# Cross-attention phase: re-staged software pipeline over five engines, with the context load and its transposes split off as stages of their own

A Trainium2 kernel in raw Bass, reviewed for correctness before it was run.

## The reference

~~~python
import numpy as np
import jax
import jax.numpy as jnp
def _softmax(x, axis=-1):
    return jax.nn.softmax(x, axis=axis)
def _gelu(x):
    return jax.nn.gelu(x, approximate=True)
def _silu(x):
    return jax.nn.silu(x)
def _sigmoid(x):
    return jax.nn.sigmoid(x)
def _layernorm(x, axis=-1, eps=1e-05):
    m = jnp.mean(x, axis=axis, keepdims=True)
    v = jnp.var(x, axis=axis, keepdims=True)
    return (x - m) / jnp.sqrt(v + eps)
def _scatter_add(tgt, idx, src, axis=0):
    return tgt.at[idx].add(src)
def _segment_sum(src, seg, n):
    return jax.ops.segment_sum(src, seg, n)
kernel_name = 'mk_decoder_preln_d1_seqx_r4_562931'
def setup_inputs(seed: int=0):
    np.random.seed(seed)
    _w = jnp.asarray
    def _rec_inputs():
        import jax
        import jax.numpy as jnp
        _rk = jax.random.key(seed)
        x = -0.0003929 + 0.9999 * jax.random.normal(jax.random.fold_in(_rk, 1), (16, 256, 256), jnp.float32)
        _lenS = 256 - jax.random.randint(jax.random.fold_in(_rk, 7), (16,), 0, max(1, 256 // 4) + 1, jnp.int32)
        _lenS2 = 256 - jax.random.randint(jax.random.fold_in(_rk, 8), (16,), 0, max(1, 256 // 4) + 1, jnp.int32)
        _ctx_512P = jax.random.normal(jax.random.fold_in(_rk, 11), (16, 16, 128), jnp.float32)
        _ctx_512c = jax.random.dirichlet(jax.random.fold_in(_rk, 511), 0.3 * jnp.ones((16,), jnp.float32), (16, 256))
        _ctx_512t = jnp.einsum('bsk,bkd->bsd', _ctx_512c, _ctx_512P)
        _ctx_512t = _ctx_512t * jax.lax.rsqrt(jnp.mean(jnp.square(_ctx_512t)) + 1e-12) * 0.953939
        ctx_512 = 4.13588e-05 + 0.999923 * (_ctx_512t + 0.3 * jax.random.normal(jax.random.fold_in(_rk, 611), (16, 256, 128), jnp.float32))
        return (x, ctx_512)
    x, ctx_512 = _rec_inputs()
    def _L0_attn_setup():
        import jax, jax.numpy as jnp
        import numpy as np
        EPS = float(np.finfo(np.float32).eps)
        B, S, F_, E, H = (8, 1024, 256, 256, 16)
        HD = E // H
        LAYER = 1
        LAMBDA_INIT = 0.8 - 0.6 * float(np.exp(-0.3 * (LAYER - 1)))
        SCALE = 1.0 / float(np.sqrt(E // 2))
        def _rms(x, g):
            return x * jax.lax.rsqrt(jnp.mean(x * x, axis=-1, keepdims=True) + EPS) * g
        key = jax.random.key(seed)
        ks = jax.random.split(key, 7)
        x = jax.random.normal(ks[0], (B, S, F_), jnp.float32)
        s = 0.02
        Wq = jax.random.normal(ks[1], (E, F_), jnp.float32) * s
        Wk = jax.random.normal(ks[2], (E, F_), jnp.float32) * s
        Wv = jax.random.normal(ks[3], (E, F_), jnp.float32) * s
        W1 = jax.random.normal(ks[4], (E, E), jnp.float32) * s
        W2 = jax.random.normal(ks[5], (E, E), jnp.float32) * s
        lambda_params = jnp.full((4,), 0.8, jnp.float32)
        g1 = jnp.ones((F_,), jnp.float32)
        g2 = jnp.ones((HD,), jnp.float32)
        g3 = jnp.ones((E,), jnp.float32)
        return dict(x=x, Wq=Wq, Wk=Wk, Wv=Wv, lambda_params=lambda_params, g1=g1, g2=g2, g3=g3, W1=W1, W2=W2)
    _L0_attn_all = _L0_attn_setup()
    _L0_attn_in = {k: v for k, v in _L0_attn_all.items() if k in ('Wq', 'Wk', 'Wv', 'lambda_params', 'g1', 'g2', 'g3', 'W1', 'W2')}
    del _L0_attn_all
    def _L0_xattn_setup():
        import jax, jax.numpy as jnp
        import numpy as np
        B, LQ, LK = (8, 512, 512)
        QD, KD, VD = (256, 128, 128)
        key = jax.random.key(seed)
        ks = jax.random.split(key, 9)
        s = 0.02
        return {'query': jax.random.normal(ks[0], (B, LQ, QD), jnp.float32), 'key': jax.random.normal(ks[1], (B, LK, KD), jnp.float32), 'value': jax.random.normal(ks[2], (B, LK, VD), jnp.float32), 'Wq': jax.random.normal(ks[3], (QD, QD), jnp.float32) * s, 'bq': jnp.zeros((QD,), jnp.float32), 'Wk': jax.random.normal(ks[4], (KD, QD), jnp.float32) * s, 'bk': jnp.zeros((QD,), jnp.float32), 'Wv': jax.random.normal(ks[5], (VD, QD), jnp.float32) * s, 'bv': jnp.zeros((QD,), jnp.float32)}
    _L0_xattn_all = _L0_xattn_setup()
    _L0_xattn_in = {k: v for k, v in _L0_xattn_all.items() if k in ('Wq', 'bq', 'Wk', 'bk', 'Wv', 'bv')}
    del _L0_xattn_all
    def _L0_ffn_setup():
        import jax, jax.numpy as jnp
        import numpy as np
        B, S, D_MODEL, D_FF, E, R, TOP_K = (4, 512, 256, 1024, 8, 16, 2)
        key = jax.random.key(seed)
        ks = jax.random.split(key, 9)
        sd = 1.0 / np.sqrt(D_MODEL)
        return {'hidden_states': jax.random.normal(ks[0], (B, S, D_MODEL), jnp.float32), 'wi': jax.random.normal(ks[1], (D_FF, D_MODEL), jnp.float32) * sd, 'bi': jax.random.normal(ks[2], (D_FF,), jnp.float32) * 0.01, 'wo': jax.random.normal(ks[3], (D_MODEL, D_FF), jnp.float32) * (1.0 / np.sqrt(D_FF)), 'bo': jax.random.normal(ks[4], (D_MODEL,), jnp.float32) * 0.01, 'lora_A': jax.random.normal(ks[5], (E, R, D_MODEL), jnp.float32) * sd, 'lora_B': jax.random.normal(ks[6], (E, D_FF, R), jnp.float32) * 0.02, 'gate_w': jax.random.normal(ks[7], (E, D_MODEL), jnp.float32) * sd, 'gate_b': jax.random.normal(ks[8], (E,), jnp.float32) * 0.01}
    _L0_ffn_all = _L0_ffn_setup()
    _L0_ffn_in = {k: v for k, v in _L0_ffn_all.items() if k in ('wi', 'bi', 'wo', 'bo', 'lora_A', 'lora_B', 'gate_w', 'gate_b')}
    del _L0_ffn_all
    return {'x': x, 'ctx_512': ctx_512, 'L0_attn_Wq': _L0_attn_in['Wq'], 'L0_attn_Wk': _L0_attn_in['Wk'], 'L0_attn_Wv': _L0_attn_in['Wv'], 'L0_attn_lambda_params': _L0_attn_in['lambda_params'], 'L0_attn_g1': _L0_attn_in['g1'], 'L0_attn_g2': _L0_attn_in['g2'], 'L0_attn_g3': _L0_attn_in['g3'], 'L0_attn_W1': _L0_attn_in['W1'], 'L0_attn_W2': _L0_attn_in['W2'], 'L0_xattn_Wq': _L0_xattn_in['Wq'], 'L0_xattn_bq': _L0_xattn_in['bq'], 'L0_xattn_Wk': _L0_xattn_in['Wk'], 'L0_xattn_bk': _L0_xattn_in['bk'], 'L0_xattn_Wv': _L0_xattn_in['Wv'], 'L0_xattn_bv': _L0_xattn_in['bv'], 'L0_ffn_wi': _L0_ffn_in['wi'], 'L0_ffn_bi': _L0_ffn_in['bi'], 'L0_ffn_wo': _L0_ffn_in['wo'], 'L0_ffn_bo': _L0_ffn_in['bo'], 'L0_ffn_lora_A': _L0_ffn_in['lora_A'], 'L0_ffn_lora_B': _L0_ffn_in['lora_B'], 'L0_ffn_gate_w': _L0_ffn_in['gate_w'], 'L0_ffn_gate_b': _L0_ffn_in['gate_b']}
def reference(x, ctx_512, L0_attn_Wq, L0_attn_Wk, L0_attn_Wv, L0_attn_lambda_params, L0_attn_g1, L0_attn_g2, L0_attn_g3, L0_attn_W1, L0_attn_W2, L0_xattn_Wq, L0_xattn_bq, L0_xattn_Wk, L0_xattn_bk, L0_xattn_Wv, L0_xattn_bv, L0_ffn_wi, L0_ffn_bi, L0_ffn_wo, L0_ffn_bo, L0_ffn_lora_A, L0_ffn_lora_B, L0_ffn_gate_w, L0_ffn_gate_b):
    import jax
    import jax.numpy as jnp
    def _L0_attn_ref(x, Wq, Wk, Wv, lambda_params, g1, g2, g3, W1, W2):
        import jax, jax.numpy as jnp
        import numpy as np
        EPS = float(np.finfo(np.float32).eps)
        B, S, F_, E, H = (8, 1024, 256, 256, 16)
        HD = E // H
        LAYER = 1
        LAMBDA_INIT = 0.8 - 0.6 * float(np.exp(-0.3 * (LAYER - 1)))
        SCALE = 1.0 / float(np.sqrt(E // 2))
        def _rms(x, g):
            return x * jax.lax.rsqrt(jnp.mean(x * x, axis=-1, keepdims=True) + EPS) * g
        b, s_len, _ = x.shape
        xn = _rms(x, g1)
        Q = jnp.einsum('bsf,ef->bse', xn, Wq).reshape(b, s_len, H, HD)
        K = jnp.einsum('bsf,ef->bse', xn, Wk).reshape(b, s_len, H, HD)
        V = jnp.einsum('bsf,ef->bse', xn, Wv).reshape(b, s_len, H, HD)
        pQ = jax.nn.elu(Q)
        pK = jax.nn.elu(K)
        Q1, Q2 = jnp.split(pQ, 2, axis=-1)
        K1, K2 = jnp.split(pK, 2, axis=-1)
        kv1 = jnp.einsum('bshe,bshd->bsed', K1, V) * SCALE
        kv2 = jnp.einsum('bshe,bshd->bsed', K2, V) * SCALE
        w1 = jnp.einsum('bshe,bsed->bshd', Q1, kv1)
        w2 = jnp.einsum('bshe,bsed->bshd', Q2, kv2)
        lmb = jnp.exp(lambda_params[0] * lambda_params[1]) - jnp.exp(lambda_params[2] * lambda_params[3]) + LAMBDA_INIT
        attn = w1 - lmb * w2
        attn = (1.0 - LAMBDA_INIT) * _rms(attn, g2)
        attn = attn.reshape(b, s_len, E)
        attn = _rms(attn, g3) + attn
        h = jax.nn.gelu(jnp.einsum('bse,fe->bsf', attn, W1), approximate=False)
        out = jnp.einsum('bsf,ef->bse', h, W2) + attn
        return out
    def _L0_xattn_ref(query, key, value, Wq, bq, Wk, bk, Wv, bv):
        import jax, jax.numpy as jnp
        import numpy as np
        B, LQ, LK = (8, 512, 512)
        QD, KD, VD = (256, 128, 128)
        q = jnp.einsum('bld,de->ble', query, Wq) + bq
        k = jnp.einsum('bld,de->ble', key, Wk) + bk
        v = jnp.einsum('bld,de->ble', value, Wv) + bv
        scores = jnp.einsum('bqe,bke->bqk', q, k)
        attn = jax.nn.softmax(scores, axis=-1)
        out = jnp.einsum('bqk,bke->bqe', attn, v)
        return out
    def _L0_ffn_ref(hidden_states, wi, bi, wo, bo, lora_A, lora_B, gate_w, gate_b):
        import jax, jax.numpy as jnp
        import numpy as np
        B, S, D_MODEL, D_FF, E, R, TOP_K = (4, 512, 256, 1024, 8, 16, 2)
        logits = jnp.einsum('bsd,ed->bse', hidden_states, gate_w) + gate_b
        scores = jax.nn.softmax(logits, axis=-1)
        top_v, top_i = jax.lax.top_k(scores, TOP_K)
        val_sum = top_v.sum(axis=-1)
        out = jnp.zeros_like(hidden_states)
        for e in range(E):
            count = (top_i == e).sum(axis=-1).astype(hidden_states.dtype)
            gate = count * val_sum
            inter = jnp.einsum('bsd,fd->bsf', hidden_states, wi) + bi + jnp.einsum('bsr,fr->bsf', jnp.einsum('bsd,rd->bsr', hidden_states, lora_A[e]), lora_B[e])
            h = jax.nn.relu(inter)
            expert_out = jnp.einsum('bsf,df->bsd', h, wo) + bo
            out = out + gate[..., None] * expert_out
        return out
    x = x + _L0_attn_ref(_layernorm(x, axis=-1), L0_attn_Wq, L0_attn_Wk, L0_attn_Wv, L0_attn_lambda_params, L0_attn_g1, L0_attn_g2, L0_attn_g3, L0_attn_W1, L0_attn_W2)
    x = x + _L0_xattn_ref(_layernorm(x, axis=-1), ctx_512, ctx_512, L0_xattn_Wq, L0_xattn_bq, L0_xattn_Wk, L0_xattn_bk, L0_xattn_Wv, L0_xattn_bv)
    x = x + _L0_ffn_ref(_layernorm(x, axis=-1), L0_ffn_wi, L0_ffn_bi, L0_ffn_wo, L0_ffn_bo, L0_ffn_lora_A, L0_ffn_lora_B, L0_ffn_gate_w, L0_ffn_gate_b)
    return x
_drawn_inputs = setup_inputs
def setup_inputs(seed=0):
    import zlib
    import numpy as np
    out = dict(_drawn_inputs(seed))
    spreads = {'L0_attn_lambda_params': (0.800000011920929, 0.2),
     'L0_attn_g1': (1.0, 0.2),
     'L0_attn_g2': (1.0, 0.2),
     'L0_attn_g3': (1.0, 0.2),
     'L0_xattn_bq': (0.0, 0.8),
     'L0_xattn_bk': (0.0, 0.8),
     'L0_xattn_bv': (0.0, 0.1)}
    factors = {'L0_ffn_bi': 8.0,
     'L0_ffn_bo': 8.0,
     'L0_ffn_lora_A': 2.816,
     'L0_ffn_lora_B': 2.797,
     'L0_ffn_gate_b': 8.0}
    for name, (base, spread) in spreads.items():
        noise = np.random.default_rng([zlib.crc32(name.encode()), seed]).standard_normal(out[name].shape)
        drawn = base * np.exp(spread * noise) if base else spread * noise
        out[name] = jnp.asarray(drawn.astype(out[name].dtype))
    for name, factor in factors.items():
        out[name] = (out[name] * factor).astype(out[name].dtype)
    return out
~~~

## The kernel before

This version passed the check below.

Parts that the change does not touch are left out, as marked.

~~~python
from contextlib import ExitStack
import numpy as np
import concourse.bass as bass
from concourse import mybir
F32 = mybir.dt.float32
F32R = mybir.dt.float32r
BF16 = mybir.dt.bfloat16
ALU = mybir.AluOpType
ACT = mybir.ActivationFunctionType
AX_X = mybir.AxisListType.X
P = 128
UNITS = 16
T = 256
TT = T // P
D = 256
KD = D // P
H, HD = 16, 16
GT = P // H
GROUPS = T // GT
C = 128
FF = 1024
FT = FF // P
EX, R = 8, 16
LN_EPS = 1e-5
RMS_EPS = float(np.finfo(np.float32).eps)
LAMBDA_INIT = 0.8 - 0.6 * float(np.exp(-0.3 * (1 - 1)))
HEAD_SCALE = 1.0 / float(np.sqrt(D // 2))
SLOT_FULL = 16 * (UNITS // 2)
class Unit:
    def __init__(self, pair, offset, least):
        self.pair, self.offset = pair, offset
        self.index = 2 * pair + offset
        self.slot = offset % 2
        self.turn = pair + offset // 2
# ... lines 35 to 39 left out
def nth(u, per_unit, k, loops=0):
    return u.index * per_unit + (k + loops * UNITS * per_unit)
def landed(u, dmas=1, loops=0):
    return u.turn * (16 * dmas) + 16 * dmas + loops * SLOT_FULL * dmas
def over_units(eng, units, stages):
    last = max(lag for lag, _ in stages)
    deepest = 4 if last <= 2 else 6
# ... lines 47 to 60 left out
def decoder(nc, x, ctx_512, Wq, Wk, Wv, lam, g1, g2, g3, W1, W2,
            xWq, xbq, xWk, xbk, xWv, xbv, wi, bi, wo, bo, lora_A, lora_B, gate_w, gate_b, out):
    assert x.shape == (UNITS, T, D)
    with ExitStack() as ctx:
        names = set()
        def sb(name, shape, dt=F32, where=ctx):
            return where.enter_context(nc.sbuf_tensor(name, shape, dt))
        def sem(name):
            assert name not in names
            names.add(name)
            return ctx.enter_context(nc.semaphore(name))
        bank = [ctx.enter_context(nc.psum_tensor(f"bank{i}", [P, 512], F32)) for i in range(8)]
# ... lines 73 to 99 left out
        qkv_d = nc.dram_tensor("qkv_scratch", (3, UNITS, T, D), F32).ap()
        w_d = nc.dram_tensor("attn_scratch", (UNITS, T, D), F32).ap()
        x1_d = nc.dram_tensor("x1_scratch", (UNITS, T, D), F32).ap()
        x2_d = nc.dram_tensor("x2_scratch", (UNITS, T, D), F32).ap()
        def tiles(dram):
            return dram.rearrange("u (i p) f -> u p i f", p=P)
        x_t, x1_t, x2_t, out_t, ctx_t = map(tiles, (x, x1_d, x2_d, out, ctx_512))
        with ExitStack() as a:
            n_in = sb("n_in", [P, 2, D], F32, a)
# ... lines 109 to 144 left out
        s_foldlo = sem("fold_lo")
        ln_in = [sem(f"ln_in{i}") for i in range(2)]
        ln_stats, ln_var, ln_ved, ln_rstd = sem("ln_stats"), sem("ln_var"), sem("ln_var_eps"), sem("ln_rstd")
        ln_norm, ln_turned, ln_hi, ln_lo = sem("ln_norm"), sem("ln_turned"), sem("ln_hi"), sem("ln_lo")
# ... lines 149 to 210 left out
        with ExitStack() as a:
            c_x = sb("c_x", [P, 2, TT, D], F32, a)
            c_c = sb("c_c", [P, 2, TT, C], F32, a)
            c_st = sb("c_st", [P, 2, TT, 6], F32, a)
# ... lines 215 to 294 left out
        EARLY = len(jobs)
# ... lines 296 to 313 left out
        N_EARLY, N_SMALL, N_LATE = 9, 9, 12
        f_chain = sem("f_chain")
        s_passed = sem("waits_passed")
        def apart(eng):
            eng.sem_inc(s_passed, 1)
        def flat(ap):
# ... lines 320 to 326 left out
        def _(sp):
# ... lines 328 to 354 left out
            def load_x(u):
                if u.has(2):
                    sp.wait_ge(ln_norm, nth(u, 1, -1, 0))
                apart(sp)
                sp.dma_start(xin[:, u.slot], x_t[u.index]).then_inc(ln_in[u.slot], 16)
            def store_qkv(u):
                sp.wait_ge(a_fin, nth(u, 2 * 3, 6))
                sp.wait_ge(a_vcopy, nth(u, 1, 1))
                for s in range(3):
                    sp.dma_start(tiles(qkv_d[s])[u.index],
                                 a_out[:, u.slot, :, s * D:(s + 1) * D]).then_inc(a_stored[u.slot], 16)
            over_units(sp, UNITS, [(0, load_x), (2, store_qkv)])
            for i in range(2):
                sp.wait_ge(a_stored[i], 3 * SLOT_FULL)
            def regroup(u, s):
                return qkv_d[s, u.index].rearrange("(g t) (h e) -> t h g e", t=GT, e=HD)
            def load_kv(u):
                if u.has(2):
                    sp.wait_ge(h_part["k"][3], nth(u, 1, -1))
                    sp.wait_ge(h_part["v"][3], nth(u, 1, -1))
                apart(sp)
                for dst, s, landing in ((h_k, 1, h_kin), (h_v, 2, h_vin)):
                    sp.dma_start(dst[:, u.slot].rearrange("p (g e) -> p g e", e=HD), regroup(u, s)).then_inc(landing[u.slot], 16)
            def load_q(u):
                if u.has(2):
                    sp.wait_ge(h_part["q"][3], nth(u, 1, -1))
                apart(sp)
                sp.dma_start(h_q[:, u.slot].rearrange("p (g e) -> p g e", e=HD), regroup(u, 0)).then_inc(h_qin[u.slot], 16)
            def store_w(u):
                sp.wait_ge(h_wd, nth(u, 1, 1))
                apart(sp)
                sp.dma_start(w_d[u.index].rearrange("(g t) (h e) -> t h g e", t=GT, e=HD),
                             h_w[:, :].rearrange("p (g e) -> p g e", e=HD)).then_inc(stored[u.slot], 16)
            def spread_k(u):
                sp.wait_ge(h_part["k"][3], nth(u, 1, 1))
                if u.has(2):
                    apart(sp)
                    sp.wait_ge(h_kv, nth(u, 1, -1))
                apart(sp)
                for t in range(GT):
                    rows = slice(t * H, (t + 1) * H)
                    sp.dma_start(h_kd[rows, u.slot, :, t, :], h_kp[rows]).then_inc(h_kdd[u.slot], 16)
            sp.wait_ge(h_zeroed, 4)
            over_units(sp, UNITS, [(0, load_kv), (0, load_q), (1, spread_k), (4, store_w)])
            for i in range(2):
                sp.wait_ge(stored[i], 1 * SLOT_FULL)
            def load_w(u):
                if u.has(2):
                    sp.wait_ge(m_n1d, nth(u, 1, -1))
                apart(sp)
                sp.dma_start(m_w[:, u.slot], tiles(w_d)[u.index]).then_inc(m_win[u.slot], 16)
            def load_mx(u):
                if u.has(2):
                    sp.wait_ge(m_xad, nth(u, 1, -1))
                apart(sp)
                sp.dma_start(m_x[:, u.slot], x_t[u.index]).then_inc(m_xin[u.slot], 16)
            def store_x1(u):
                sp.wait_ge(m_yd, nth(u, 1, 1))
                apart(sp)
                sp.dma_start(x1_t[u.index], m_y[:, u.slot]).then_inc(stored[u.slot], 16)
            over_units(sp, UNITS, [(0, load_w), (2, load_mx), (4, store_x1)])
            for i in range(2):
                sp.wait_ge(stored[i], 2 * SLOT_FULL)
            def load_xc(u):
                if u.has(2):
                    sp.wait_ge(c_xbd, nth(u, 1, -1))
                    apart(sp)
                    sp.wait_ge(ln_norm, nth(u, 1, -1, 1))
                    apart(sp)
                    sp.wait_ge(c_cnlo, nth(u, 1, -1))
                    apart(sp)
                    sp.wait_ge(c_cturned, nth(u, 1, -1))
                apart(sp)
                sp.dma_start(c_x[:, u.slot], x1_t[u.index]).then_inc(ln_in[u.slot], 16)
                sp.dma_start(c_c[:, u.slot], ctx_t[u.index]).then_inc(c_cin[u.slot], 16)
            def store_x2(u):
                sp.wait_ge(c_yd, nth(u, 2, 2))
                apart(sp)
                sp.dma_start(x2_t[u.index], c_y[:, u.slot]).then_inc(stored[u.slot], 16)
            over_units(sp, UNITS, [(0, load_xc), (2, store_x2)])
            for i in range(2):
                sp.wait_ge(stored[i], 3 * SLOT_FULL)
            sp.dma_start(borow[:, :], bo.rearrange("(a n) -> a n", a=1).broadcast_to([P, D])).then_inc(s_w["small"], 16)
            def load_x2(u):
                if u.has(2):
                    sp.wait_ge(ln_norm, nth(u, 1, -1, 2))
                    apart(sp)
                    sp.wait_ge(f_xbd, nth(u, 1, -1))
                apart(sp)
                sp.dma_start(f_x[:, u.slot], x2_t[u.index]).then_inc(ln_in[u.slot], 16)
            def store_out(u):
                sp.wait_ge(f_yd, nth(u, 2, 2))
                apart(sp)
                sp.dma_start(out_t[u.index], f_y[:, u.slot]).then_inc(stored[u.slot], 16)
            over_units(sp, UNITS, [(0, load_x2), (4, store_out)])
            for i in range(2):
                sp.wait_ge(stored[i], 4 * SLOT_FULL)
        def product(pe, acc, left, right, first=True, last=True, skip=False):
            for n, (a, b) in enumerate(((1, 0), (0, 1), (0, 0))):
                ins = pe.matmul(acc, left(a), right(b), start=first and n == 0, stop=last and n == 2,
                                skip_group_check=skip)
            return ins
        @block.tensor
        def _(pe):
            pe.wait_ge(s_const, 1)
            pe.wait_ge(s_w["early"], 16 * N_EARLY)
# ... lines 461 to 501 left out
            def project(u):
# ... lines 503 to 519 left out
                ins.then_inc(a_v, 1)
            over_units(pe, UNITS, [(2, project), (1, turn_x)])
            pe.wait_ge(a_elud, 2 * UNITS)
            pe.wait_ge(a_vcopy, UNITS)
            PAIRS = [(2, 0), (0, 2), (1, 1), (1, 0), (0, 1), (0, 0)]
# ... lines 525 to 538 left out
            def heads_out(u):
# ... lines 540 to 543 left out
                grouped(bank[2 + u.slot], h_qd[:, u.slot], h_mp[:, u.slot]).then_inc(h_out, 1)
            over_units(pe, UNITS, [(2, heads_kv), (3, heads_out)])
            pe.wait_ge(h_wd, UNITS)
            def turn_attn(u):
                pe.wait_ge(m_a2d, nth(u, 1, 1))
                if u.has(2):
                    pe.wait_ge(m_lo, nth(u, 1, -1))
                turn(bank[u.slot], m_a2[:, u.slot]).then_inc(m_turned, 1)
            def hidden(u):
                pe.wait_ge(m_lo, nth(u, 1, 1))
                if u.has(2):
                    pe.wait_ge(m_gelu, nth(u, 1, -1))
                for f in range(KD):
                    for k in range(KD):
                        ins = product(pe, bank[2 + u.slot][:, f * T:(f + 1) * T],
                                      lambda p: w1T[p][:, k, f * P:(f + 1) * P],
                                      lambda p: m_aT[u.slot][p][:, k, :], k == 0, k == KD - 1)
                ins.then_inc(m_h, 1)
            def mixed(u):
                pe.wait_ge(m_glo, nth(u, 1, 1))
                if u.has(2):
                    pe.wait_ge(m_yd, nth(u, 1, -1))
                for i in range(TT):
                    for k in range(KD):
                        ins = product(pe, bank[4 + u.slot][:, i * D:(i + 1) * D],
                                      lambda p: m_hT[u.slot][p][:, k, i * P:(i + 1) * P],
                                      lambda p: w2T[p][:, k, :], k == 0, k == KD - 1)
                ins.then_inc(m_o, 1)
            over_units(pe, UNITS, [(4, hidden), (3, turn_attn), (4, mixed)])
            pe.wait_ge(m_yd, UNITS)
            def turn_cx(u):
                pe.wait_ge(c_cin[u.slot], landed(u))
                if u.has(1):
                    pe.wait_ge(c_clo, nth(u, 1, 0))
                for i in range(TT):
                    ins = pe.transpose(bank[1][:, i * P:(i + 1) * P], c_c[:, u.slot, i, :], identf[:, :])
                ins.then_inc(c_cturned, 1)
                pe.wait_ge(ln_norm, nth(u, 1, 1, 1))
                if u.has(1):
                    pe.wait_ge(ln_lo, nth(u, 1, 0, 1))
                turn(bank[0], c_xn[:, u.slot]).then_inc(ln_turned, 1)
            def queries(u):
                pe.wait_ge(ln_lo, nth(u, 1, 1, 1))
                if u.has(1):
                    pe.wait_ge(c_ulo, nth(u, 1, 0))
                for k in range(KD):
                    ins = product(pe, bank[2][:, 0:T], lambda p: mT[p][:, k, :],
                                  lambda p: c_xT[u.slot][p][:, k, :], k == 0, k == KD - 1)
                ins.then_inc(c_u, 1)
            def scores(u):
                pe.wait_ge(c_ulo, nth(u, 1, 1))
                pe.wait_ge(c_clo, nth(u, 1, 1))
                if u.has(1):
                    pe.wait_ge(c_pd, nth(u, 2, 0))
                for i in range(TT):
                    ins = product(pe, bank[3][:, i * T:(i + 1) * T],
                                  lambda p: c_uT[u.slot][p][:, i * P:(i + 1) * P],
                                  lambda p: c_cT[u.slot][p][:, :])
                ins.then_inc(c_s, 1)
            def turn_p(u):
                pe.wait_ge(c_pd, nth(u, 2, 2))
                if u.has(1):
                    pe.wait_ge(c_plo, nth(u, 1, 0))
                turn(bank[4], c_p).then_inc(c_pturned, 1)
            def value(u):
                pe.wait_ge(c_plo, nth(u, 1, 1))
                pe.wait_ge(c_cnlo, nth(u, 1, 1))
                if u.has(1):
                    pe.wait_ge(c_olo, nth(u, 1, 0))
                for k in range(TT):
                    ins = product(pe, bank[5][:, 0:T], lambda p: c_ch[u.slot][p][:, k, :],
                                  lambda p: c_pT[p][:, k, :], k == 0, k == TT - 1)
                ins.then_inc(c_o, 1)
            def crossed(u):
                pe.wait_ge(c_olo, nth(u, 1, 1))
                if u.has(2):
                    pe.wait_ge(c_yd, nth(u, 2, -2))
                for i in range(TT):
                    ins = product(pe, bank[6 + u.slot][:, i * D:(i + 1) * D],
                                  lambda p: c_oT[p][:, i * P:(i + 1) * P], lambda p: xwv[p][:, :])
                ins.then_inc(c_f, 1)
            over_units(pe, UNITS, [(2, scores), (1, turn_cx), (2, turn_p), (2, value), (1, queries), (2, crossed)])
            pe.wait_ge(c_yd, 2 * UNITS)
            def turn_f(u):
                pe.wait_ge(ln_norm, nth(u, 1, 1, 2))
                if u.has(1):
                    pe.wait_ge(ln_lo, nth(u, 1, 0, 2))
                turn(bank[0], f_xn[:, u.slot]).then_inc(ln_turned, 1)
            def adapters_in(u):
                pe.wait_ge(ln_lo, nth(u, 1, 1, 2))
                if u.has(1):
                    pe.wait_ge(f_ad_, nth(u, 1, 0))
                    pe.wait_ge(f_top1, nth(u, 1, 0))
                for n, w in enumerate((gwT, laT)):
                    for k in range(KD):
                        ins = product(pe, bank[1][:, n * T:(n + 1) * T], lambda p: w[p][:, k, :],
                                      lambda p: f_xT[u.slot][p][:, k, :], k == 0, k == KD - 1)
                ins.then_inc(f_la, 1)
            def turn_logits(u):
                pe.wait_ge(f_lTd, nth(u, 1, 1))
                pe.wait_ge(f_ad_, nth(u, 1, 1))
                for i in range(TT):
                    ins = pe.transpose(bank[1][:, i * P:(i + 1) * P], f_lT[:, i * P:(i + 1) * P], identf[:, :])
                ins.then_inc(f_lturned, 1)
            def turn_masks(u):
                pe.wait_ge(f_md, nth(u, 2, 2))
                if u.has(1):
                    pe.wait_ge(f_adm, nth(u, 3, 0))
# ... lines 652 to 689 left out
            def fed(i):
# ... lines 691 to 700 left out
                return emit
            over_units(pe, UNITS, [(2, adapters_in), (3, hidden_a), (2, turn_logits), (4, fed(0)),
                                   (3, hidden_b), (2, turn_masks), (1, turn_f), (4, fed(1))])
        @block.scalar
        def _(act):
# ... lines 706 to 731 left out
            def a_exps(u):
# ... lines 733 to 743 left out
                act.activation(a_out[:, u.slot, :, 2 * D:3 * D],
                               bank[4 * u.slot + 3][:, :].rearrange("p (i d) -> p i d", i=TT),
                               ACT.Copy).then_inc(a_vcopy, 1)
            over_units(act, UNITS, [(2, a_exps), (1, a_split)])
            for i in range(2):
                act.wait_ge(a_stored[i], 3 * SLOT_FULL)
# ... lines 750 to 779 left out
            def w_copy(u):
# ... lines 781 to 783 left out
                act.activation(h_w[:, :], bank[2 + u.slot][:, :], ACT.Copy).then_inc(h_wd, 1)
            over_units(act, UNITS, [(2, q_parts), (1, kv_parts), (2, q_second), (1, kv_rest), (4, w_copy), (2, m_parts)])
            for i in range(2):
                act.wait_ge(stored[i], 1 * SLOT_FULL)
# ... lines 788 to 804 left out
            def m_gelus(u):
# ... lines 806 to 808 left out
                act.activation(m_g[:, u.slot], bank[2 + u.slot][:, :], ACT.Gelu).then_inc(m_gelu, 1)
            over_units(act, UNITS, [(4, m_gelus), (3, m_split), (2, m_squares3), (0, m_squares)])
            for i in range(2):
                act.wait_ge(stored[i], 2 * SLOT_FULL)
            def c_context(u):
                act.wait_ge(c_cturned, nth(u, 1, 1))
                if u.has(2):
                    act.wait_ge(c_s, nth(u, 1, -1))
                act.activation(c_cT[u.slot][0][:, :], bank[1][:, 0:T], ACT.Copy).then_inc(c_chi, 1)
            def c_split(u):
                act.wait_ge(ln_turned, nth(u, 1, 1, 1))
                if u.has(2):
                    act.wait_ge(c_u, nth(u, 1, -1))
                act.activation(flat(c_xT[u.slot][0][:, :, :]), bank[0][:, :], ACT.Copy).then_inc(ln_hi, 1)
            def c_exps(u):
                act.wait_ge(c_nbd, nth(u, 1, 1))
                if u.has(1):
                    act.wait_ge(c_pturned, nth(u, 1, 0))
                    act.wait_ge(c_invd, nth(u, 1, 0))
                for i in range(TT):
                    act.activation(c_p[:, i], bank[3][:, i * T:(i + 1) * T], ACT.Exp, bias=c_nb[:, i:i + 1],
                                   accum_out=c_sum[:, i:i + 1]).then_inc(c_pd, 1)
            def c_psplit(u):
                act.wait_ge(c_pturned, nth(u, 1, 1))
                if u.has(1):
                    act.wait_ge(c_o, nth(u, 1, 0))
                act.activation(flat(c_pT[0][:, :, :]), bank[4][:, :], ACT.Copy).then_inc(c_phi, 1)
            def c_osplit(u):
                act.wait_ge(c_o, nth(u, 1, 1))
                if u.has(1):
                    act.wait_ge(c_f, nth(u, 1, 0))
                act.activation(c_oT[0][:, :], bank[5][:, 0:T], ACT.Copy).then_inc(c_ohi, 1)
            over_units(act, UNITS, [(1, c_context), (2, c_exps), (1, c_split), (2, c_psplit), (2, c_osplit)])
            for i in range(2):
                act.wait_ge(stored[i], 3 * SLOT_FULL)
            def f_split(u):
                act.wait_ge(ln_turned, nth(u, 1, 1, 2))
                if u.has(2):
                    act.wait_ge(f_base, nth(u, 4, -4))
                act.activation(flat(f_xT[u.slot][0][:, :, :]), bank[0][:, :], ACT.Copy).then_inc(ln_hi, 1)
            def f_adapters(u):
                act.wait_ge(f_la, nth(u, 1, 1))
                if u.has(1):
                    act.wait_ge(f_lturned, nth(u, 1, 0))
                act.activation(f_lT[:, :], bank[1][:, 0:T], ACT.Copy).then_inc(f_lTd, 1)
                if u.has(2):
                    act.wait_ge(f_adm, nth(u, 3, -3))
                act.activation(f_a[:, u.slot], bank[1][:, T:2 * T], ACT.Copy).then_inc(f_ad_, 1)
            def f_exps(u):
                act.wait_ge(f_top1, nth(u, 1, 1))
                if u.has(1):
                    act.wait_ge(f_top2, nth(u, 1, 0))
                act.activation(flat(f_ex[:, :, :]), flat(f_sh[:, :, :]), ACT.Exp).then_inc(f_exd, 1)
            def relus(u, j, ready, out_slot, done, back):
                act.wait_ge(ready, nth(u, 4, j + 1))
                if j >= 2 or u.has(1):
                    act.wait_ge(f_hsd, nth(u, 4, j - 1))
                for c in range(2):
                    f = 2 * j + c
# ... lines 868 to 874 left out
            def relus_b(u):
# ... lines 876 to 879 left out
                relus(u, 3, f_more, f_h2, f_h2d, 0)
            over_units(act, UNITS, [(2, f_adapters), (3, relus_a), (2, f_exps), (3, relus_b), (1, f_split)])
        @block.vector
        def _(dve):
# ... lines 884 to 913 left out
            def moments(u, loops, src, st, mv):
                dve.wait_ge(ln_in[u.slot], landed(u, 1, loops))
                for i in range(TT):
                    ins = dve.bn_stats(st[:, u.slot, i, :], src[:, u.slot, i, :])
                ins.then_inc(ln_stats, 1)
                dve.wait_ge(ln_stats, nth(u, 1, 1, loops))
                apart(dve)
                for i in range(TT):
                    ins = dve.bn_aggr(mv[:, u.slot, i, :], st[:, u.slot, i, :])
# ... lines 923 to 941 left out
            def a_elus(u):
                for i in range(TT):
# ... lines 944 to 946 left out
                    dve.scalar_tensor_tensor(out=a_elu[:, i], in0=bank[4 * u.slot + 1 + i][:, :], scalar=0.0,
                                             in1=a_exp[:, i], op0=ALU.max, op1=ALU.add).then_inc(a_elud, 1)
            over_units(dve, UNITS, [(1, a_moments), (2, a_elus), (1, a_normalise), (1, a_low)])
            for i in range(2):
                dve.wait_ge(a_stored[i], 3 * SLOT_FULL)
# ... lines 952 to 968 left out
            def spread_q(part):
# ... lines 970 to 977 left out
                return emit
            over_units(dve, UNITS, [(2, spread_q(0)), (2, q_part3), (1, k_part3), (2, spread_q(1)), (2, spread_q(2)),
                                    (2, m_rest), (2, m_part3)])
            for i in range(2):
# ... lines 982 to 1027 left out
            def m_residual(u):
# ... lines 1029 to 1032 left out
                dve.tensor_tensor(flat(m_y[:, u.slot]), bank[4 + u.slot][:, :], flat(m_xa[:, u.slot]), ALU.add).then_inc(m_yd, 1)
            over_units(dve, UNITS, [(3, m_third), (3, m_sum), (2, m_heads), (4, m_gsplit), (3, m_low), (3, m_with_x),
                                    (4, m_residual), (0, m_sums)])
            for i in range(2):
                dve.wait_ge(stored[i], 2 * SLOT_FULL)
            def c_moments(u):
                moments(u, 1, c_x, c_st, c_mv)
            def c_normalise(u):
                if u.has(2):
                    dve.wait_ge(ln_turned, nth(u, 1, -1, 1))
                    dve.wait_ge(c_rrd, nth(u, 1, -1))
                normalise(u, 1, c_x, c_mv, c_rs, c_xn)
            def c_constant(u):
                dve.wait_ge(c_rrd, nth(u, 1, 1))
                dve.tensor_reduce(c_r[:, u.slot], c_rr[:, :, :], AX_X, ALU.add).then_inc(c_rd, 1)
            def c_clow(u):
                low(u, c_chi, c_cT[u.slot][0][:, :], c_cT[u.slot][1][:, :], bank[1][:, 0:T], c_clo)
            def c_low(u):
                low(u, ln_hi, flat(c_xT[u.slot][0][:, :, :]), flat(c_xT[u.slot][1][:, :, :]), bank[0][:, :], ln_lo, 1)
            def c_usplit(u):
                dve.wait_ge(c_u, nth(u, 1, 1))
                if u.has(2):
# ... lines 1055 to 1057 left out
                dve.scalar_tensor_tensor(out=c_uT[u.slot][1][:, :], in0=bank[2][:, 0:T], scalar=bqk[:, 0:1],
                                         in1=c_uT[u.slot][0][:, :].bitcast(F32), op0=ALU.add,
                                         op1=ALU.subtract).then_inc(c_ulo, 1)
            def c_max(u):
                dve.wait_ge(c_s, nth(u, 1, 1))
                dve.tensor_reduce(c_mx[:, :], bank[3][:, :].rearrange("p (i k) -> p i k", i=TT),
                                  AX_X, ALU.max).then_inc(c_mxd, 1)
                dve.wait_ge(c_mxd, nth(u, 1, 1))
                dve.scalar_tensor_tensor(out=c_mr[:, :], in0=c_r[:, u.slot], scalar=bqbk[:, 0:1], in1=c_mx[:, :],
                                         op0=ALU.add, op1=ALU.add).then_inc(c_mrd, 1)
                dve.wait_ge(c_mrd, nth(u, 1, 1))
                if u.has(1):
                    dve.wait_ge(c_pd, nth(u, 2, 0))
                dve.scalar_tensor_tensor(out=c_nb[:, :], in0=c_r[:, u.slot], scalar=bqbk[:, 0:1], in1=c_mr[:, :],
                                         op0=ALU.add, op1=ALU.subtract).then_inc(c_nbd, 1)
            def c_plow(u):
                dve.wait_ge(c_pd, nth(u, 2, 2))
                dve.reciprocal(c_inv[:, :], c_sum[:, :]).then_inc(c_invd, 1)
                low(u, c_phi, flat(c_pT[0][:, :, :]), flat(c_pT[1][:, :, :]), bank[4][:, :], c_plo)
            def c_olow(u):
                low(u, c_ohi, c_oT[0][:, :], c_oT[1][:, :], bank[5][:, 0:T], c_olo)
            def c_residual(u):
                dve.wait_ge(c_f, nth(u, 1, 1))
                dve.wait_ge(c_xbd, nth(u, 1, 1))
                dve.wait_ge(c_invd, nth(u, 1, 1))
                if u.has(2):
                    dve.wait_ge(stored[u.slot], u.turn * 16 + 2 * SLOT_FULL)
                for i in range(TT):
                    dve.scalar_tensor_tensor(out=c_y[:, u.slot, i], in0=bank[6 + u.slot][:, i * D:(i + 1) * D],
                                             scalar=c_inv[:, i:i + 1], in1=c_xb[:, u.slot, i],
                                             op0=ALU.mult, op1=ALU.add).then_inc(c_yd, 1)
            over_units(dve, UNITS, [(1, c_moments), (2, c_max), (1, c_clow), (1, c_normalise), (2, c_plow),
                                    (1, c_low), (2, c_olow), (1, c_usplit), (1, c_constant), (2, c_residual)])
            for i in range(2):
                dve.wait_ge(stored[i], 3 * SLOT_FULL)
            def f_moments(u):
                moments(u, 2, f_x, f_st, f_mv)
            def f_normalise(u):
                if u.has(2):
                    dve.wait_ge(ln_turned, nth(u, 1, -1, 2))
                normalise(u, 2, f_x, f_mv, f_rs, f_xn)
            def f_low(u):
                low(u, ln_hi, flat(f_xT[u.slot][0][:, :, :]), flat(f_xT[u.slot][1][:, :, :]), bank[0][:, :], ln_lo, 2)
            chain = {"n": 0, "sem": f_chain}
            LINKS = 11
            def link(u, ins):
                chain["n"] += 1
                ins.then_inc(chain["sem"], 1)
                dve.wait_ge(chain["sem"], nth(u, LINKS, chain["n"]))
            def f_shift(u):
                chain["n"] = 0
                dve.wait_ge(f_lturned, nth(u, 1, 1))
                link(u, dve.tensor_tensor(f_lg[:, :, :], bank[1][:, 0:TT * P].rearrange("p (i e) -> p i e", i=TT)[:, :, 0:EX],
                                          gbrow[:, :].rearrange("p (o e) -> p o e", o=1).broadcast_to([P, TT, EX]), ALU.add))
                link(u, dve.tensor_reduce(f_mx[:, :], f_lg[:, :, :], AX_X, ALU.max))
                dve.tensor_tensor(f_sh[:, :, :], f_lg[:, :, :],
                                  f_mx[:, :].rearrange("p (i o) -> p i o", o=1).broadcast_to([P, TT, EX]),
                                  ALU.subtract).then_inc(f_top1, 1)
            def f_rank(u):
# ... lines 1117 to 1184 left out
            def f_residual(i):
# ... lines 1186 to 1195 left out
                return emit
            over_units(dve, UNITS, [(1, f_moments), (3, f_keep), (2, f_shift), (3, hidden_split(0)), (1, f_normalise),
                                    (4, f_residual(0)), (2, f_rank),
                                    (3, hidden_split(1)), (3, hidden_split(2)), (2, f_masked), (3, hidden_split(3)),
                                    (1, f_low), (4, f_residual(1))])
        @block.gpsimd
        def _(pool):
# ... lines 1203 to 1227 left out
            def rstd(u, step_sem, ready, src, scale, add, tmp, out_ap, width, done, loops=0):
                pool.wait_ge(*ready)
                apart(pool)
                pool.tensor_scalar(tmp, src, scale, add, ALU.mult, ALU.add).then_inc(step_sem, 1)
                pool.wait_ge(step_sem, nth(u, 1, 1, loops))
# ... lines 1233 to 1238 left out
            def a_final(u):
                for i in range(TT):
                    pool.wait_ge(a_elud, nth(u, 2, i + 1))
                    if i == 0 and u.has(2):
                        pool.wait_ge(a_stored[u.slot], u.turn * 48)
                    apart(pool)
                    for lo, hi, fac in ((0, P, HEAD_SCALE), (P, D, qfac[:, 0:1]), (D, 2 * D, 1.0)):
                        pool.tensor_scalar(a_out[:, u.slot, i, lo:hi], a_elu[:, i, lo:hi], -1.0, fac,
# ... lines 1247 to 1249 left out
            def h_zero(u):
                if isinstance(u.index, int) and u.index < 4:
                    pool.memset(wide_flat[:, u.index * quarter:(u.index + 1) * quarter], 0.0).then_inc(h_zeroed, 1)
            over_units(pool, UNITS, [(1, a_rstds), (2, a_final), (0, h_zero)])
            for i in range(2):
                pool.wait_ge(a_stored[i], 3 * SLOT_FULL)
# ... lines 1256 to 1267 left out
            def h_qrest(u):
                rest(u, "q", by_e(h_q[:, u.slot]), in_e(h_qp[:, 0]), in_e(h_r[:, 1]))
            over_units(pool, UNITS, [(2, h_qrest), (1, h_rests)])
            for i in range(2):
                pool.wait_ge(stored[i], 1 * SLOT_FULL)
# ... lines 1273 to 1276 left out
            def m_rthird(u):
                if u.has(1):
                    pool.wait_ge(m_t3d, nth(u, 2, 0))
                rstd(u, m_m3d, (m_s3d, nth(u, 2, 2)), m_s3[:, :], 1.0 / D, RMS_EPS, m_m3[:, :], m_r3[:, :], TT, m_r3d)
            over_units(pool, UNITS, [(1, m_rheads), (2, m_rthird)])
            for i in range(2):
                pool.wait_ge(stored[i], 2 * SLOT_FULL)
            def c_rstds(u):
                if u.has(2):
                    pool.wait_ge(ln_norm, nth(u, 1, -1, 1))
                rstd(u, ln_ved, (ln_var, nth(u, 1, 1, 1)), c_mv[:, u.slot, :, 1], 1.0, LN_EPS,
                     c_ve[:, u.slot], c_rs[:, u.slot], TT, ln_rstd, 1)
            def c_natural(u):
                pool.wait_ge(c_cin[u.slot], landed(u))
                if u.has(2):
                    pool.wait_ge(c_o, nth(u, 1, -1))
                hi, lo = (flat(c_ch[u.slot][p][:, :, :]) for p in range(2))
                apart(pool)
                pool.tensor_scalar(hi, flat(c_c[:, u.slot]), 1.0, 0.0, ALU.mult, ALU.add).then_inc(c_cnhi, 1)
                pool.wait_ge(c_cnhi, nth(u, 1, 1))
                pool.tensor_tensor(lo, flat(c_c[:, u.slot]), hi.bitcast(F32), ALU.subtract).then_inc(c_cnlo, 1)
            def c_products(u):
                pool.wait_ge(ln_norm, nth(u, 1, 1, 1))
                if u.has(1):
                    pool.wait_ge(c_rd, nth(u, 1, 0))
                for i in range(TT):
                    ins = pool.tensor_tensor(c_rr[:, i], c_xn[:, u.slot, i], wbkrow[:, :], ALU.mult)
                ins.then_inc(c_rrd, 1)
                if u.has(2):
                    pool.wait_ge(c_yd, nth(u, 2, -2))
                pool.wait_ge(ln_in[u.slot], landed(u, 1, 1))
                for i in range(TT):
                    ins = pool.tensor_tensor(c_xb[:, u.slot, i], c_x[:, u.slot, i], bvrow[:, :], ALU.add)
                ins.then_inc(c_xbd, 1)
            over_units(pool, UNITS, [(1, c_rstds), (1, c_natural), (1, c_products)])
            for i in range(2):
                pool.wait_ge(stored[i], 3 * SLOT_FULL)
            def f_rstds(u):
                if u.has(2):
                    pool.wait_ge(ln_norm, nth(u, 1, -1, 2))
                rstd(u, ln_ved, (ln_var, nth(u, 1, 1, 2)), f_mv[:, u.slot, :, 1], 1.0, LN_EPS,
                     f_ve[:, u.slot], f_rs[:, u.slot], TT, ln_rstd, 2)
            def f_sums(j):
                def emit(u):
                    pool.wait_ge(f_h1d, nth(u, 4, j + 1))
                    pool.wait_ge(f_h2d, nth(u, 4, j + 1))
                    if j >= 2 or u.has(1):
                        pool.wait_ge(f_hlo, nth(u, 4, j - 1))
                    pool.tensor_tensor(f_hs[:, j % 2], f_h1[:, j % 2], f_h2[:, j % 2], ALU.add).then_inc(f_hsd, 1)
                return emit
            def f_bias(u):
                pool.wait_ge(f_top2, nth(u, 1, 1))
                apart(pool)
                for i in range(TT):
                    ins = pool.tensor_scalar(f_bo[:, i], borow[:, :], f_vs2[:, i:i + 1], 0.0, ALU.mult, ALU.add)
                ins.then_inc(f_bod, 1)
                pool.wait_ge(f_bod, nth(u, 1, 1))
                pool.wait_ge(ln_in[u.slot], landed(u, 1, 2))
                if u.has(2):
                    pool.wait_ge(f_yd, nth(u, 2, -2))
                pool.tensor_tensor(flat(f_xb[:, u.slot]), flat(f_bo[:, :, :]), flat(f_x[:, u.slot]), ALU.add).then_inc(f_xbd, 1)
            pool.wait_ge(s_w["small"], 16 * (N_SMALL + 1))
            over_units(pool, UNITS, [(1, f_rstds), (3, f_sums(0)), (3, f_sums(1)), (3, f_sums(2)), (3, f_sums(3)),
                                     (2, f_bias)])
_INS = ["x", "ctx_512", "L0_attn_Wq", "L0_attn_Wk", "L0_attn_Wv", "L0_attn_lambda_params", "L0_attn_g1",
# ... lines 1342 to 1344 left out
def kernel(**inputs):
# ... lines 1346 to 1351 left out
    for name in _INS:
        a = _np.ascontiguousarray(inputs[name])
        arrays[f"in_{name}_dram"] = a
        args.append(nc.dram_tensor(f"in_{name}_dram", a.shape, _mybir.dt.from_np(a.dtype), kind="ExternalInput").ap())
    out = nc.dram_tensor("out_0_dram", (16, 256, 256), _mybir.dt.float32, kind="ExternalOutput").ap()
# ... lines 1357 to 1360 left out
~~~

## The change

The cross-attention phase runs as a software pipeline over 16 units, and the change deepens it from a largest lag of two to three. Normalising stays at lag 1, the context path, queries and scores run at lag 2, and the softmax tail, value product, output projection and residual run at lag 3. `load_xc` and `turn_cx` are each split so that the context moves separately from `x1`. The stages on each engine are reordered.

~~~diff
--- before.py
+++ after.py
@@ -414,25 +414,27 @@
                 sp.dma_start(x1_t[u.index], m_y[:, u.slot]).then_inc(stored[u.slot], 16)
             over_units(sp, UNITS, [(0, load_w), (2, load_mx), (4, store_x1)])
             for i in range(2):
                 sp.wait_ge(stored[i], 2 * SLOT_FULL)
-            def load_xc(u):
+            def load_x1(u):
                 if u.has(2):
                     sp.wait_ge(c_xbd, nth(u, 1, -1))
                     apart(sp)
                     sp.wait_ge(ln_norm, nth(u, 1, -1, 1))
-                    apart(sp)
+                apart(sp)
+                sp.dma_start(c_x[:, u.slot], x1_t[u.index]).then_inc(ln_in[u.slot], 16)
+            def load_context(u):
+                if u.has(2):
                     sp.wait_ge(c_cnlo, nth(u, 1, -1))
                     apart(sp)
                     sp.wait_ge(c_cturned, nth(u, 1, -1))
                 apart(sp)
-                sp.dma_start(c_x[:, u.slot], x1_t[u.index]).then_inc(ln_in[u.slot], 16)
                 sp.dma_start(c_c[:, u.slot], ctx_t[u.index]).then_inc(c_cin[u.slot], 16)
             def store_x2(u):
                 sp.wait_ge(c_yd, nth(u, 2, 2))
                 apart(sp)
                 sp.dma_start(x2_t[u.index], c_y[:, u.slot]).then_inc(stored[u.slot], 16)
-            over_units(sp, UNITS, [(0, load_xc), (2, store_x2)])
+            over_units(sp, UNITS, [(1, load_context), (0, load_x1), (3, store_x2)])
             for i in range(2):
                 sp.wait_ge(stored[i], 3 * SLOT_FULL)
             sp.dma_start(borow[:, :], bo.rearrange("(a n) -> a n", a=1).broadcast_to([P, D])).then_inc(s_w["small"], 16)
             def load_x2(u):
@@ -570,15 +572,16 @@
                                       lambda p: w2T[p][:, k, :], k == 0, k == KD - 1)
                 ins.then_inc(m_o, 1)
             over_units(pe, UNITS, [(4, hidden), (3, turn_attn), (4, mixed)])
             pe.wait_ge(m_yd, UNITS)
-            def turn_cx(u):
+            def turn_context(u):
                 pe.wait_ge(c_cin[u.slot], landed(u))
                 if u.has(1):
                     pe.wait_ge(c_clo, nth(u, 1, 0))
                 for i in range(TT):
                     ins = pe.transpose(bank[1][:, i * P:(i + 1) * P], c_c[:, u.slot, i, :], identf[:, :])
                 ins.then_inc(c_cturned, 1)
+            def turn_cx(u):
                 pe.wait_ge(ln_norm, nth(u, 1, 1, 1))
                 if u.has(1):
                     pe.wait_ge(ln_lo, nth(u, 1, 0, 1))
                 turn(bank[0], c_xn[:, u.slot]).then_inc(ln_turned, 1)
@@ -621,9 +624,10 @@
                 for i in range(TT):
                     ins = product(pe, bank[6 + u.slot][:, i * D:(i + 1) * D],
                                   lambda p: c_oT[p][:, i * P:(i + 1) * P], lambda p: xwv[p][:, :])
                 ins.then_inc(c_f, 1)
-            over_units(pe, UNITS, [(2, scores), (1, turn_cx), (2, turn_p), (2, value), (1, queries), (2, crossed)])
+            over_units(pe, UNITS, [(2, turn_context), (2, queries), (3, turn_p), (2, scores), (3, value),
+                                   (1, turn_cx), (3, crossed)])
             pe.wait_ge(c_yd, 2 * UNITS)
             def turn_f(u):
                 pe.wait_ge(ln_norm, nth(u, 1, 1, 2))
                 if u.has(1):
@@ -837,9 +841,9 @@
                 act.wait_ge(c_o, nth(u, 1, 1))
                 if u.has(1):
                     act.wait_ge(c_f, nth(u, 1, 0))
                 act.activation(c_oT[0][:, :], bank[5][:, 0:T], ACT.Copy).then_inc(c_ohi, 1)
-            over_units(act, UNITS, [(1, c_context), (2, c_exps), (1, c_split), (2, c_psplit), (2, c_osplit)])
+            over_units(act, UNITS, [(2, c_context), (3, c_psplit), (3, c_osplit), (1, c_split), (2, c_exps)])
             for i in range(2):
                 act.wait_ge(stored[i], 3 * SLOT_FULL)
             def f_split(u):
                 act.wait_ge(ln_turned, nth(u, 1, 1, 2))
@@ -1085,10 +1089,10 @@
                 for i in range(TT):
                     dve.scalar_tensor_tensor(out=c_y[:, u.slot, i], in0=bank[6 + u.slot][:, i * D:(i + 1) * D],
                                              scalar=c_inv[:, i:i + 1], in1=c_xb[:, u.slot, i],
                                              op0=ALU.mult, op1=ALU.add).then_inc(c_yd, 1)
-            over_units(dve, UNITS, [(1, c_moments), (2, c_max), (1, c_clow), (1, c_normalise), (2, c_plow),
-                                    (1, c_low), (2, c_olow), (1, c_usplit), (1, c_constant), (2, c_residual)])
+            over_units(dve, UNITS, [(1, c_moments), (2, c_clow), (2, c_usplit), (3, c_plow), (1, c_normalise),
+                                    (2, c_constant), (2, c_max), (3, c_olow), (1, c_low), (3, c_residual)])
             for i in range(2):
                 dve.wait_ge(stored[i], 3 * SLOT_FULL)
             def f_moments(u):
                 moments(u, 2, f_x, f_st, f_mv)
@@ -1307,9 +1311,9 @@
                 pool.wait_ge(ln_in[u.slot], landed(u, 1, 1))
                 for i in range(TT):
                     ins = pool.tensor_tensor(c_xb[:, u.slot, i], c_x[:, u.slot, i], bvrow[:, :], ALU.add)
                 ins.then_inc(c_xbd, 1)
-            over_units(pool, UNITS, [(1, c_rstds), (1, c_natural), (1, c_products)])
+            over_units(pool, UNITS, [(1, c_rstds), (2, c_products), (2, c_natural)])
             for i in range(2):
                 pool.wait_ge(stored[i], 3 * SLOT_FULL)
             def f_rstds(u):
                 if u.has(2):
~~~

## The check

The check is the build for the chip, then a run in the instruction-level simulator with its race detector on. The run must end, and the outputs must be finite and agree with the reference within bounds. The ways it can end:

A. it passes
B. a data race: two accesses to the same memory (SBUF, PSUM or DRAM) that nothing orders, a PSUM bank conflict among them
C. a semaphore race: a wait that different increments can meet, or an increment or clear that is not ordered with a wait and can change what the wait sees
D. deadlock or hang: instructions wait on each other for ever, whether the build finds the cycle, the simulator stops, or the run times out
E. NaN or inf turns up in an output or on the way
F. wrong values: finite, but they differ from the reference by more than the check allows
G. a read of memory that was never written or still holds another tile's data, or an access out of bounds
H. the build refuses the kernel: no space, an operand or instruction that the hardware rules do not allow, or a check of the builder such as low-precision accumulation
I. the chip stops the program with an error

## The review, before the run

The arithmetic, shapes, dtypes, buffers and semaphore increments do not change. What can break is a cycle of waits, or an ordering that only the old program order supplied.

**Deadlock.** In trip T the engines run the following.
- PE: context(T-2), queries(T-2), turn_p(T-3), scores(T-2), value(T-3), turn_cx(T-1), crossed(T-3).
- ACT: context(T-2), psplit(T-3), osplit(T-3), split(T-1), exps(T-2).
- DVE: moments(T-1), clow, usplit(T-2), plow(T-3), normalise(T-1), constant, max(T-2), olow(T-3), low(T-1), residual(T-3).

One valid order inside a trip starts with moments, turn_context, queries, turn_p, c_context and c_psplit. It goes on with clow, usplit, plow, rstds, products, scores, value, normalise, constant and max. It ends with turn_cx, osplit, split, exps, olow, crossed, low and residual. Every other wait on PE, ACT, DVE and Pool reaches an earlier trip, such as `c_rd` of T-3 for products(T-2). On SP, `load_x1(T)` needs `c_xbd` of T-2, which Pool gives in trip T from inputs of trip T-1. No cycle exists.

**Loop edges.** Lag 3 makes `deepest` 6, and `heads_out` already ran at lag 3 with a largest lag of 3. Loop units start at index 3 or more on those engines, so `has(2)` holds.

**DMA semaphores.** The next load into a `c_c` slot waits for `c_cnlo` and `c_cturned` of u-2. Both consumers of `c_cin` have then passed their waits. The `c_x` slot waits for `c_xbd` and `ln_norm` in the same way. One transfer is in flight per slot, so `landed(u)` stays exact. `stored` is held by the wait in `c_residual`.

**PSUM.** The skill's PSUM page treats any two engines on the same bank and quadrant as a collision, so each bank needs a full handover.
- Banks 0, 1, 4 and 5: the next write waits for the low-part semaphore (`ln_lo`, `c_clo`, `c_plo`, `c_olo`), which follows the ACT read.
- Bank 2 waits for `c_ulo`, and bank 3 for both `c_pd` counts of u-1.
- Banks 6 and 7 wait for `c_yd` at 2u-2.

**Cross-engine SBUF.** `c_p` waits for `c_pturned`, `c_sum` for `c_invd`, `c_pT` for `c_o`, and `c_oT` for `c_f`. `c_xT` waits for `c_u`, `c_cT` for `c_s`, and `c_rr` for `c_rd`. `c_xn` waits for `ln_turned` and `c_rrd`, `c_xb` for `c_yd`, and `c_ch` for `c_o`. All are explicit and none depends on a lag. The guard of `c_uT` lies in lines left out and is untouched.

**Same-engine DVE hazards.** The skill's VectorE page says program order alone does not make a read after write safe.
- `c_constant(u)` now stands directly before `c_max(u)`. The first read of `c_r` comes after `c_max` issues a later reduce and waits on `c_mxd`. In-order completion then covers `c_r`. The passing `bn_stats` loop relies on the same rule, since only its last instruction increments `ln_stats`.
- `c_inv` has one buffer. `c_plow` and `c_residual` are both at lag 3, so each residual reads its own unit's value, after `c_invd`. Before the next `reciprocal`, trips up to 16 have the `ln_stats` wait. Trip 17 has `c_usplit`, which presumably waits on its own high part.
- Trip 18 holds only plow(15), olow(15) and residual(15). Its `dve.reciprocal(c_inv[:, :], c_sum[:, :])` follows the reads of residual(14) with only `c_pd` between them. `c_pd` at 32 does not depend on `c_yd` of unit 14. Formerly the `c_mxd` wait of c_max(15) stood between them.

That last pair is the place of least trust. It is a write after read on one in-order engine, so the values hold; a detector that demands a semaphore there too would report a race.

**Phase ends.** PE still waits for `c_yd` at 32, and the others for `stored` at 3*SLOT_FULL. `c_yd` of unit 15 follows every other access of the phase but those of the `store_x2` DMAs.

**Numerics.** Unchanged.

Chances: A 0.69, B 0.18, C 0.02, D 0.05, E 0.01, F 0.02, G 0.01, H 0.02, I 0.00.
Forecast: A.

## The result

The version failed with a data race.

~~~text
RaceCondition: Single-core race (core 0)
WRITE(c_inv) without proper synchronization with prior op READ(c_inv) which is DVE instruction #1135, but this WRITE is only synchronized with DVE instructions through #1134.
Prior Instruction I-8791 : DVE TensorScalarPtr wait:S[stored0]>=368 out=[dt.float32@c_y_set:[[1024, 128], [1, 256]]] in=[dt.float32@bank6_set:[[512, 128], [1, 256]], dt.float32@c_inv_set:[[2, 128], [1, 1]], dt.float32@c_xb_set:[[1024, 128], [1, 256]]] op0=AluOpType.mult reverse0=False op1=AluOpType.add reverse1=False apply_transpose=False is_tensor_scalar_addr=False is_scalar_tensor_tensor=True is_tensor_tensor_scan=False negate_second_output=False  update:S[c_yd]++1
Current Instruction I-8794 : DVE Reciprocal wait:S[c_pd]>=32 out=[dt.float32@c_inv_set:[[2, 128], [1, 2]]] in=[dt.float32@c_sum_set:[[2, 128], [1, 2]]]  update:S[c_invd]++1
~~~

## The repair

A later version passed the same check. Against the failing version:

~~~diff
--- before.py
+++ after.py
@@ -1070,18 +1070,20 @@
                 dve.scalar_tensor_tensor(out=c_mr[:, :], in0=c_r[:, u.slot], scalar=bqbk[:, 0:1], in1=c_mx[:, :],
                                          op0=ALU.add, op1=ALU.add).then_inc(c_mrd, 1)
                 dve.wait_ge(c_mrd, nth(u, 1, 1))
                 if u.has(1):
                     dve.wait_ge(c_pd, nth(u, 2, 0))
                 dve.scalar_tensor_tensor(out=c_nb[:, :], in0=c_r[:, u.slot], scalar=bqbk[:, 0:1], in1=c_mr[:, :],
                                          op0=ALU.add, op1=ALU.subtract).then_inc(c_nbd, 1)
             def c_plow(u):
                 dve.wait_ge(c_pd, nth(u, 2, 2))
+                if u.has(1):
+                    dve.wait_ge(c_yd, nth(u, 2, 0))
                 dve.reciprocal(c_inv[:, :], c_sum[:, :]).then_inc(c_invd, 1)
                 low(u, c_phi, flat(c_pT[0][:, :, :]), flat(c_pT[1][:, :, :]), bank[4][:, :], c_plo)
             def c_olow(u):
                 low(u, c_ohi, c_oT[0][:, :], c_oT[1][:, :], bank[5][:, 0:T], c_olo)
             def c_residual(u):
                 dve.wait_ge(c_f, nth(u, 1, 1))
                 dve.wait_ge(c_xbd, nth(u, 1, 1))
                 dve.wait_ge(c_invd, nth(u, 1, 1))
                 if u.has(2):
~~~

## Why

**The fault.** `c_inv` has one buffer, `[P, TT]`, shared by all units. `c_plow` writes it with `dve.reciprocal(c_inv[:, :], c_sum[:, :])`, and `c_residual` reads it through `scalar=c_inv[:, i:i + 1]`. Both run on DVE. After the change, at unit 15, no wait shows that the reads of unit 14 have ended before the write.

**Placing the two instructions.** The write waits for `S[c_pd]>=32`. `nth(u, 2, 2)` is 2·index + 2, so this is unit 15, and lag 3 puts it in trip 18. The read waits for `S[stored0]>=368`. `u.turn * 16 + 2 * SLOT_FULL` with `SLOT_FULL` = 128 gives turn 7 in slot 0, which is unit 14, in trip 17. That wait stands before the `i` loop, so the read named is the first of the unit's two.

**What ordered them before.** `c_max`, `c_plow` and `c_residual` all had lag 2. On DVE, `c_residual(14)` closed trip 16 and `c_max(15)` came in trip 17, ahead of `c_plow(15)`. The waits on `c_mxd` and `c_mrd` for later DVE instructions therefore covered the residual. The wait on `c_pd` covered it as well, since `c_exps(15)` waits for `c_nbd` of unit 15.

**What the change did.** `c_max` stays at lag 2, while `c_plow` and `c_residual` move to lag 3. Now `c_max(15)` and `c_residual(14)` are both in trip 17, with the max first. The chain `c_nbd`, `c_exps`, `c_pd` then reaches back only to an instruction before the residual, so `c_pd` at 32 says nothing about it.

**Why it appears at unit 15.** Up to trip 16, `c_moments` runs on DVE between the last residual and the reciprocal, and it waits on its own `ln_stats`. That covers the residual as a side effect. In trip 17 there is no `c_moments`, and the cover must come from `c_clow` or `c_usplit`, whose relevant lines are partly left out. Trip 18 contains only `c_plow(15)`, `c_olow(15)` and `c_residual(15)`, so nothing lies in between.

**The numbers in the message.** The write is ordered "through #1134" and the read is #1135. `c_residual(14)` waits for `c_f`, and `crossed(14)` on PE waits for `c_olo`, which `c_olow(14)` raises on DVE. DVE thus knows that its own work is complete up to `c_olow(14)`, the stage just before the residual. That #1134 is the last instruction of that stage is inferred from this chain, because the body of `low` is left out.

**The repair.** The repair adds two lines:

- `dve.wait_ge(c_yd, nth(u, 2, 0))` waits for 2·index. For unit 15 this is 30, which is 15 units with two increments each, so both residual instructions of unit 14 have completed.
- `if u.has(1):` leaves out the first unit, which has no predecessor.

This is a cure and not a silencing: the write is now tied to the completion of the reads of the value it overwrites, in every trip. It adds no deadlock, because `c_residual(u-1)` stands before `c_plow(u)` in DVE's code order. Nothing else differs between the failing and the passing version, so these lines alone account for the result.

**Not settled.** The message names one read. The second read of unit 14, at `i` = 1, was equally uncovered by the code, but no message names it. Whether the output values of the failing version were right is not shown.

## On a chip

Probably harmless on a chip, but nothing shown measures it. The skill's VectorE page has the next operation wait until the pipe drains but adds that one which is not held starts earlier, so it does not settle the case. Its measured failure without a semaphore is a read after a write, whereas this is a write after a read. The run shows only the checker's objection.

## The review in hindsight

The review named the cause exactly, the pair `c_residual(14)` and `c_plow(15)` in trip 18 with only `c_pd` between them, and still chose A. The step that went wrong is the weight put on the first half of "It is a write after read on one in-order engine, so the values hold; a detector that demands a semaphore there too would report a race."

The review took it as likelier, without checking, that the detector lets program order on one engine stand for this kind of pair. The forecast turned on whether anything orders the two accesses, and holding values did not answer that.

The printed code offered no support for the assumption. The review itself noted "Formerly the `c_mxd` wait of c_max(15) stood between them", so the passing version contained no such unguarded pair on `c_inv` and its pass was no evidence of tolerance. Following `c_pd` back through `c_nbd` to `c_max(15)`, which now stands before `c_residual(14)`, would have shown that the last trip has no completion wait for the residual ahead of the reciprocal. Having found an unordered pair on the same bytes, the review should have given B the larger chance.

The deadlock trace held up: the repaired version, with the same stage order and one wait more, passed the check.

## What to carry to other kernels

When stages move to different lags, list every single-buffered tile whose writer and reader share an engine, and name the semaphore that proves the old reads complete before the next write. The race detector here did not accept program order on DVE for a write after a read. Trace the drain trips separately, because stages that run out of units take their incidental waits with them. A direct wait on the reader's own semaphore, as the repair has, does not lean on the waits of other stages, but check that the reads stand earlier in the same engine's code, or the wait never ends.
